# A change to a kernel

A Trainium2 kernel in raw Bass. Each change is traced through the code before it is run; then its result is given, and at the end why.

## The inputs

From the reference program:

~~~python
kernel_name = 'mk_lm_tower_d1_tok_ids2048_r4_e46c6d'
~~~

The reference program's inputs, by name, type and shape:

~~~text
x: int32 [16, 256]
L0_tok_emb_table: float32 [128, 512]
L0_tok_norm_weight: float32 [512]
L0_tok_proj_weight: float32 [512, 512]
L0_attn_Wq: float32 [512, 512]
L0_attn_Wk: float32 [512, 512]
L0_attn_Wv: float32 [512, 512]
L0_attn_Wo: float32 [512, 512]
L0_attn_gamma: float32 [32]
L0_attn_beta: float32 [32]
L0_ffn_SU_ug: float32 [512]
L0_ffn_SU_dp: float32 [2048]
L0_ffn_Wscale_ug: float32 [4096]
L0_ffn_Wscale_dp: float32 [512]
L0_ffn_W_up: float32 [2048, 512]
L0_ffn_W_gate: float32 [2048, 512]
L0_ffn_W_down: float32 [512, 2048]
~~~

## The kernel

This version passes the check below. Parts that the changes do not touch are left out, as marked.

~~~python
from contextlib import ExitStack
import concourse.bass as bass
from concourse import mybir
ALU = mybir.AluOpType
ACT = mybir.ActivationFunctionType
AX = mybir.AxisListType
F32 = mybir.dt.float32
F16 = mybir.dt.float16
I32 = mybir.dt.int32
U32 = mybir.dt.uint32
P = 128
SLOTS = 32
UNIT_SLOTS = 24
W_TOP = 2.0 ** 9
V_TOP = 2.0 ** 10
A_TOP = 2.0 ** 10
TINY = 1e-30
EXPONENT = 0x7F800000
def units_of_slot(s):
    if s < UNIT_SLOTS:
# ... lines 21 to 26 stand in the diff
    BATCH, SEQ = x.shape
    DH = gamma.shape[0]
    H = D // DH
    INTER = w_up.shape[0]
    DC = D // P
    FT = INTER // P
    T = 512
    NB = BATCH * SEQ // T
    QUADS = H // 4
    GROUPS = 2 * INTER // 512
    GU_UNITS = GROUPS * DC
    UNITS = GU_UNITS + FT
    PARAMS = 9 * 16
    assert VOCAB == P and SEQ == 256 and D == 512 and DH == 32 and FT == 16 and T == 2 * SEQ
    x_rows = x.rearrange("(n s) t -> n (s t)", s=2)
    x_cols = x.rearrange("(n s) (c p) -> n p (s c)", s=2, p=P)
    out_rows = out.rearrange("(n s) (c p) d -> n (s c) p d", s=2, p=P)
# ... lines 44 to 46 left out
    with ctx:
# ... lines 48 to 54 left out
        att = sb("att", [P, 2, H, P], F16)
# ... lines 56 to 63 left out
        xT = sb("xT", [P, 2, DC, T], F16)
        h1 = sb("h1", [P, 2, 4, D])
        oT = sb("oT", [P, 2, QUADS, T], F16)
        prod = sb("prod", [P, 2, T])
        p16 = sb("p16", [P, 2, 4, T], F16)
        cnt = sb("cnt", [P, T])
        onehotT = sb("onehotT", [P, T], F16)
        onehot = sb("onehot", [P, 4, P], F16)
        ids_b = sb("ids_b", [P, T], I32)
        ids_c = sb("ids_c", [P, 4], I32)
        ids_f = sb("ids_f", [P, 4])
        wide = sb("wide", [P, D])
# ... lines 76 to 83 stand in the diff
        mv = sb("mv", [P, 2])
# ... lines 85 to 87 left out
        su_u = sb("su_u", [P, DC])
        su_d = sb("su_d", [P, FT])
        ws_g = sb("ws_g", [P, 2 * FT])
        ws_d = sb("ws_d", [P, DC])
        sc = sb("sc", [P, 2 * FT])
        kap = sb("kap", [P, FT])
        vn = sb("vn", [P, 16])
        gl = sb("gl", [P, 8])
        k_o, k_d = gl[:, 0:1], gl[:, 1:2]
        raw = [hid[:, 0, 0:8, :].rearrange("p a b -> p (a b)").bitcast(F32),
# ... lines 98 to 107 stand in the diff
        g32 = wgu[:, :, :, :, :].rearrange("p a b c d -> p (a b c d)").bitcast(F32)
        d32 = wd[:, :, :, :].rearrange("p a b c -> p (a b c)").bitcast(F32)
# ... lines 110 to 114 left out
        xTf = d32[:, 4608:5120]
        qk = d32[:, 5120:6144]
# ... lines 117 to 122 stand in the diff
        GATE, UP = banks[0:2], banks[2:4]
        Y = banks[0:4]
        PICK = banks[4:6]
        COUNT = banks[7]
        HEADS = [banks[6 + i][:, 0:8 * (DH + 1)].rearrange("p (i d) -> p i d", d=DH + 1) for i in range(2)]
        WOUT = banks[6:8]
        TURN, HADA = banks[0:2], banks[2:4]
# ... lines 130 to 132 left out
        emb_ss emb_n t_ready t_copied vt_ready vt_copied proj_ready tok_ready x1_ready qkv_ready
# ... lines 134 to 140 stand in the diff
        wo_ready h1_done bn_done mv_done ve_done rstd_done xn_done xh_done xl_done
        flip_ready xT_done
        gate_ready up_ready silu_done a_done ah_done al_done y_ready y_done y_last_done""".split()
        S = {n: sem(n) for n in names}
# ... lines 145 to 147 left out
        def _(sp):
# ... lines 149 to 155 left out
            def gu_load(g):
                if g >= 3:
                    sp.wait_ge(S["turned"], 4 * (g - 2))
# ... lines 159 to 173 stand in the diff
                    sp.wait_ge(S["onehotT_ready"], n)
                    nc.sync.dma_start(ids_b[:, :], x_rows[bass.ds(n, 1), :].broadcast_to([P, T])).then_inc(S["ids_land"], 16)
                    sp.wait_ge(S["c_land"], 16)
# ... lines 177 to 179 left out
                for m in range(4):
                    sp.wait_ge(S["c_land"], 16)
                    if m < 3:
# ... lines 183 to 189 stand in the diff
            block_io(NB - 1, None)
            sp.wait_ge(S["stored"], 16 * 4 * NB)
            sp.wait_ge(S["h_stored"], 16)
        @block.gpsimd
        def _(pool):
            steps = [0]
            def link(ins):
                steps[0] += 1
                ins.then_inc(S["pool_step"], 1)
                pool.wait_ge(S["pool_step"], steps[0])
            link(nc.gpsimd.memset(mhalf[:, :], -0.5))
            def power(dst, src):
                return nc.gpsimd.tensor_tensor(dst, src, mhalf[:, 0:src.shape[1]], ALU.pow)
            def part(v):
                return v[:, :, 0:v.shape[2] * 5 // 8]
            def gu_mix(g, st):
                src, dst = (raw[g % 3], mixed) if st == 0 else (mixed, raw[g % 3])
                v, t = [x.rearrange("p (q a b) -> p q a b", a=2, b=P << st) for x in (src, dst)]
                if st == 0:
                    pool.wait_ge(S["gu_land%d" % (g % 3)], 16 * (g // 3 + 1))
                    if g:
                        pool.wait_ge(S["mixB_dve"], g)
                        pool.wait_ge(S["mixB_pool"], g)
                else:
                    pool.wait_ge(S["gu_rn"], g + 1)
                    pool.wait_ge(S["mixA_dve"], g + 1)
                    pool.wait_ge(S["mixA_pool"], g + 1)
                nc.gpsimd.tensor_tensor(part(t[:, :, 1, :]), part(v[:, :, 0, :]), part(v[:, :, 1, :]), ALU.subtract)\
                    .then_inc(S["mixA_pool" if st == 0 else "mixB_pool"], 1)
                if st == 1:
                    power(rn[:, 4 * g:4 * g + 4], ss[:, 4 * g:4 * g + 4]).then_inc(S["gu_pow"], 1)
# ... lines 221 to 233 left out
            power(red[:, 3:4], red[:, 2:3]).then_inc(S["wo_scale"], 1)
            gu_mix(0, 0)
# ... lines 236 to 293 stand in the diff
                    nc.gpsimd.tensor_tensor(x16[:, 1, :], wide[:, :], x16[:, 0, :], ALU.subtract)\
                        .then_inc(S["xl_done"], 1)
            def feed(b, s):
                if s < FT:
                    pool.wait_ge(S["ah_done"], FT * b + s + 1)
# ... lines 299 to 306 stand in the diff
                    attend(b + 1, s)
# ... lines 308 to 310 left out
        def _(dve):
            steps = [0]
            def link(ins):
                steps[0] += 1
                ins.then_inc(S["dve_step"], 1)
                dve.wait_ge(S["dve_step"], steps[0])
            def power_of_two(dst, src):
                return nc.vector.tensor_scalar(dst.bitcast(U32), src.bitcast(U32), EXPONENT, None, ALU.bitwise_and)
            def butterfly(t, v, done):
                k = v.shape[3] * 5 // 8
                nc.vector.tensor_tensor(t[:, :, 0, :], v[:, :, 0, :], v[:, :, 1, :], ALU.add)
                nc.vector.tensor_tensor(t[:, :, 1, k:], v[:, :, 0, k:], v[:, :, 1, k:], ALU.subtract).then_inc(done, 1)
            def gu_mix(g, st):
                src, dst = (raw[g % 3], mixed) if st == 0 else (mixed, raw[g % 3])
                v, t = [x.rearrange("p (q a b) -> p q a b", a=2, b=P << st) for x in (src, dst)]
                if st == 0:
                    dve.wait_ge(S["gu_land%d" % (g % 3)], 16 * (g // 3 + 1))
                    if g:
# ... lines 329 to 338 stand in the diff
            def gu_scale(g):
                c = slice(4 * g, 4 * g + 4)
# ... lines 341 to 352 stand in the diff
            dve.wait_ge(S["pow_given"], 1)
            nc.vector.scalar_tensor_tensor(embn, emb_s, stat[:, 1:2], nw_b, ALU.mult, ALU.mult).then_inc(S["emb_n"], 1)
            dve.wait_ge(S["wv_sq"], 4)
            nc.vector.tensor_scalar(vn[:, 0:4], vn[:, 12:16], TINY, None, ALU.max).then_inc(S["wv_ss"], 1)
            dve.wait_ge(S["wv_diag"], 1)
            link(power_of_two(vn[:, 4:8], vn[:, 4:8]))
# ... lines 359 to 365 stand in the diff
            dve.wait_ge(S["pow_given"], 2)
            nc.vector.tensor_scalar(h_tok, banks[7][:, :], stat[:, 3:4], None, ALU.mult).then_inc(S["tok_ready"], 1)
# ... lines 368 to 383 left out
            nc.vector.tensor_scalar(k_o, gl[:, 4:5], 2.0 ** -15 / V_TOP, None, ALU.mult).then_inc(S["wo_scale"], 1)
            nc.vector.memset(val[:, 0, :, DH:DH + 1], 1.0)
            nc.vector.memset(val[:, 1, :, DH:DH + 1], 0.0).then_inc(S["v_lo"], 1)
# ... lines 387 to 392 stand in the diff
            def wide_row(v, n):
                return v.rearrange("p (a d) -> p a d", a=1).broadcast_to([P, n, DH])
            for i in range(2):
                last = nc.vector.tensor_tensor(heads(qk[:, 512 * i:512 * i + 512]), heads(banks[2 + i][:, :]),
# ... lines 397 to 409 left out
            nc.vector.scalar_tensor_tensor(val[:, 1, :, 0:DH], heads(banks[4][:, :]), V_TOP, val[:, 0, :, 0:DH],
                                           ALU.mult, ALU.subtract)\
                .then_inc(S["v_lo"], 1)
# ... lines 413 to 418 stand in the diff
                                               ALU.mult, ALU.subtract).then_inc(S["wo_lo"], 1)
            att_v = att[:, :, :, :].rearrange("p l (q j) v -> p l j q v", j=4)
            for j in range(4):
# ... lines 422 to 428 stand in the diff
                link(nc.vector.tensor_scalar(ebound.bitcast(U32), ebound.bitcast(U32), 0x7FFFFFFF, None, ALU.bitwise_and))
                link(nc.vector.scalar_tensor_tensor(ebound, inv[:, 0:FT], float(D), ebound, ALU.mult, ALU.mult))
                link(nc.vector.tensor_tensor(ebound, inv[:, FT:2 * FT], ebound, ALU.mult))
                link(nc.vector.tensor_scalar(ebound, ebound, TINY, None, ALU.max))
                link(nc.vector.reciprocal(ebound, ebound))
# ... lines 434 to 486 stand in the diff
                    nc.vector.scalar_tensor_tensor(wgu[:, 1, u // 4, u % 4, :], HADA[u % 2][:, :], su_u[:, u % 4:u % 4 + 1],
                                                   wgu[:, 0, u // 4, u % 4, :], ALU.mult, ALU.subtract).then_inc(S["w_lo"], 1)
                else:
                    f = u - GU_UNITS
                    nc.vector.scalar_tensor_tensor(wd[:, 1, f, :], HADA[u % 2][:, :], su_e[:, f:f + 1],
                                                   wd[:, 0, f, :], ALU.mult, ALU.subtract).then_inc(S["w_lo"], 1)
# ... lines 493 to 505 left out
            def attend(n, s):
# ... lines 507 to 515 left out
                if s in (4, 8, 12, 16):
# ... lines 517 to 529 left out
                    for k in range(2):
                        last = nc.vector.tensor_tensor(
                            wide[:, 256 * k:256 * k + 256].rearrange("p (i d) -> p i d", d=DH), HEADS[k][:, :, 0:DH],
# ... lines 533 to 540 stand in the diff
                    row = h1[:, bass.ds(n % 2, 1), m, :].rearrange("p a d -> p (a d)")
# ... lines 542 to 556 left out
            def feed(b, s):
                if s < FT:
# ... lines 559 to 563 left out
                    nc.vector.scalar_tensor_tensor(a32[:, :], UP[s % 2][:, :], kap[:, s:s + 1], sg[:, :],
                                                   ALU.mult, ALU.mult).then_inc(S["a_done"], 1)
            def finish(b, m):
                i = 4 * b + m
# ... lines 568 to 581 stand in the diff
# ... lines 582 to 584 left out
                    if s in (20, 24, 28):
# ... lines 586 to 592 stand in the diff
                finish(NB - 1, m)
        @block.scalar
        def _(act):
# ... lines 596 to 604 left out
            def square_sum(dst, src, name):
                if squares:
# ... lines 607 to 613 stand in the diff
                act.wait_ge(S["gu_land%d" % (g % 3)], 16 * (g // 3 + 1))
                for i in range(4):
                    square_sum(ss[:, 4 * g + i:4 * g + i + 1], raw[g % 3][:, 512 * i:512 * i + 512], "gu_ss")
# ... lines 617 to 623 stand in the diff
# ... lines 624 to 640 left out
            nc.scalar.dma_start(h_table, h_tok).then_inc(S["h_stored"], 16)
            for u in range(10, 16):
                small_copy(u)
# ... lines 644 to 649 stand in the diff
            for k in range(DC):
                act.wait_ge(S["t_ready"], 17 + k)
                copy(wo_t[:, 0, k, :], TURN[k % 2][:, :], scale=vn[:, k:k + 1]).then_inc(S["wo_hi"], 1)
# ... lines 653 to 662 left out
            def turn_copy(u):
                act.wait_ge(S["turned"], u + 1)
                if u >= 2:
# ... lines 666 to 677 stand in the diff
                    f = u - GU_UNITS
                    if f == 0:
                        act.wait_ge(S["e_ready"], 3)
                    copy(wd[:, 0, f, :], HADA[u % 2][:, :], scale=su_e[:, f:f + 1]).then_inc(S["w_hi"], 1)
            def attend(n, s):
# ... lines 683 to 686 left out
                if s < H:
                    i = H * n + s
                    act.wait_ge(S["p_done"], i + 1)
# ... lines 690 to 715 stand in the diff
            def feed(b, s):
                if s < FT:
                    i = FT * b + s
                    act.wait_ge(S["gate_ready"], i + 1)
                    nc.scalar.activation(sg[:, :], GATE[s % 2][:, :], ACT.Silu, scale=sc[:, s:s + 1]).then_inc(S["silu_done"], 1)
                    act.wait_ge(S["a_done"], i + 1)
# ... lines 722 to 739 stand in the diff
                    attend(b + 1, s)
# ... lines 741 to 744 left out
        def _(pe):
            mm = nc.tensor.matmul
            def turn(bank, pieces, rights, done):
                for i in range(4):
                    if rights is None:
                        last = nc.tensor.transpose(bank[:, i * P:(i + 1) * P], pieces(i), ident)
                    else:
                        last = mm(bank[:, i * P:(i + 1) * P], pieces(i), rights(i), start=True, stop=True)
                last.then_inc(done, 1)
# ... lines 754 to 760 left out
            def small_unit(u):
                if u >= 2 and u < 18:
                    pe.wait_ge(S["t_copied"], u - 1)
                if u >= 18:
# ... lines 765 to 771 stand in the diff
# ... lines 772 to 804 left out
            def turn_unit(u):
                if u >= 2:
                    pe.wait_ge(S["turned_copied"], u - 1)
                else:
                    pe.wait_ge(S["wo_lo"], 3 + u)
                if u < GU_UNITS:
                    g, k = u // 4, u % 4
                    if k == 0:
                        pe.wait_ge(S["gu_diag"], g + 1)
# ... lines 814 to 830 stand in the diff
                    pe.wait_ge(S["w_lo"], u - 1)
                else:
                    pe.wait_ge(S["a_sq"], 4)
                mm(HADA[u % 2][:, :], hada, wt[:, u % 2, :], start=True, stop=True).then_inc(S["hada_ready"], 1)
            def attend(n, s):
                if s == 0:
# ... lines 837 to 841 left out
                    for i in range(2):
                        c = SEQ * i
# ... lines 844 to 862 stand in the diff
                        pe.wait_ge(S["count_copied"], n + 1)
                    for m in range(4):
                        for j in range(4):
                            for w, p in ((0, 0), (1, 0), (0, 1)):
                                first = m % 2 == 0 and j == 0 and w == 0 and p == 0
                                final = m % 2 == 1 and j == 3 and p == 1
# ... lines 869 to 876 stand in the diff
                        for m in range(4):
# ... lines 878 to 885 stand in the diff
                    bank = PICK[m % 2][:, :].bitcast(F16)
                    for i in range(2):
                        for k in range(DC):
# ... lines 889 to 896 stand in the diff
# ... lines 897 to 903 left out
            def feed(b, s):
# ... lines 905 to 920 left out
                else:
# ... lines 922 to 929 left out
                    for f in range(4 * part, 4 * part + 4):
                        last = split_mm(Y[m][:, :], [hid[:, l, f, c] for l in range(2)],
                                        [wd[:, l, f, :] for l in range(2)], f == 0, f == FT - 1)
                    if part == 3:
# ... lines 934 to 943 stand in the diff
# ... lines 944 to 956 left out
    ident = np.eye(P, dtype=np.float32)
# ... lines 958 to 980 left out
~~~

## The check

Each version is built for the chip and then run in the instruction-level simulator with its race detector on. The run must end, and the outputs must be finite and agree with the reference within bounds. A version can fail by a data race, a semaphore race, a deadlock, NaN or inf, wrong values, a read of memory that it has not written, or a refusal by the build. The simulator fills memory that was never written with NaN and refuses most reads of bytes that still belong to an earlier tile. The race detector takes semaphore waits and drains, with what follows from them, as order. Queue order serves between TensorE's matmuls and transposes, except in the row-tile case below; on another engine it does not order a compute instruction's write after an earlier compute instruction's read, whatever the distance. It also counts as data races, when nothing orders them, two engines on one PSUM bank and 32-partition quadrant, reads included; two matmuls from different row tiles of one tiling mode into one bank and quadrant; and two Pool instructions in which different Q7 cores both read or both write the same 16 partitions, the cores being counted from each operand's start partition. A wait on an engine's compute instruction covers its earlier compute instructions. Most reads of SBUF or PSUM bytes last written under another tensor's name are refused, padding included.

## Change 1, to the kernel above

~~~diff
--- before.py
+++ after.py
@@ -21,6 +21,14 @@
         g = s // 3
         return [[4 * g, 4 * g + 1], [4 * g + 2], [4 * g + 3]][s % 3]
     return [32 + 2 * (s - UNIT_SLOTS), 33 + 2 * (s - UNIT_SLOTS)]
+SUMS_AT = (4, 8, 12, 16)
+O_FLIP_AT = (5, 9, 13, 18)
+ROWS_AT = (18, 21, 24, 26)
+WO_AT = (19, 22, 25, 27)
+X_FLIP_AT = (22, 25, 27, 30)
+DOWN_MIX_AT = ((3, 0, 0), (4, 0, 1), (5, 0, 2), (6, 0, 3), (7, 1, 0), (8, 1, 1), (9, 1, 2), (10, 2, 0), (11, 2, 1),
+               (12, 3, 0), (13, 3, 1), (18, 1, 3), (19, 3, 2), (20, 3, 3), (21, 2, 2), (22, 2, 3))
+DOWN_SQUARES_AT = (3, 6, 9, 12)
 def tower(nc, x, emb, norm_w, proj_w, wq, wk, wv, wo, gamma, beta, su_ug, su_dp, wsc_ug, wsc_dp,
           w_up, w_gate, w_down, c_square, c_half, c_column, out):
     VOCAB, D = emb.shape
@@ -76,8 +84,8 @@
         sg = sb("sg", [P, T])
         x16 = sg[:, :].bitcast(F16).rearrange("p (l d) -> p l d", l=2)
         a32 = sb("a32", [P, T])
-        o_out = a32
         h_row = sb("h_row", [P, D])
+        o_out = [a32, a32, a32, h_row]
         o16 = h_row[:, :].bitcast(F16).rearrange("p (l d) -> p l d", l=2)
         zr = sb("zr", [P, 4, 4])
         bn = sb("bn", [P, 6])
@@ -98,10 +106,11 @@
                hid[:, 0, 8:16, :].rearrange("p a b -> p (a b)").bitcast(F32),
                hid[:, 1, 0:8, :].rearrange("p a b -> p (a b)").bitcast(F32)]
         mixed = hid[:, 1, 8:16, :].rearrange("p a b -> p (a b)").bitcast(F32)
-        down_tmp = p16[:, :, :, :].rearrange("p a b c -> p (a b c)").bitcast(F32)
         late = h1[:, 1, :, :].rearrange("p a b -> p (a b)")
         wt = late[:, 0:1024].rearrange("p (a b) -> p a b", a=2)
-        diag = late[:, 1024:1536].rearrange("p (a b) -> p a b", a=4)
+        v_diag, gu_diag, d_diag = [x.rearrange("p (a b) -> p a b", a=4) for x in
+                                   (late[:, 1024:1536], a32[:, :], prod[:, 0, :])]
+        gu_diags = [gu_diag, v_diag]
         ss, rn, rnp, inv = [late[:, 1792 + 32 * i:1824 + 32 * i] for i in range(4)]
         ebound, einv, su_e, ssd, st4, red = [late[:, 1920 + 16 * i:1936 + 16 * i] for i in range(6)]
         ident, hada = late[:, 1536:1664], late[:, 1664:1792]
@@ -117,6 +126,12 @@
         qk2 = d32[:, 6144:7168]
         gb = d32[:, 7168:7232]
         stat = d32[:, 7232:7360]
+        quarter = [d32[:, 2048 * i:2048 * i + 2048] for i in range(4)]
+        spare = xT[:, :, :, :].rearrange("p a b c -> p (a b c)").bitcast(F32)
+        down_path = [[quarter[0], quarter[1], quarter[0], quarter[1], quarter[3]],
+                     [quarter[2], quarter[1], quarter[2], quarter[1], raw[2]],
+                     [quarter[0], spare, quarter[0], quarter[1], raw[0]],
+                     [quarter[2], spare, quarter[2], quarter[1], mixed]]
         qkT = d32[:, 2048:3072]
         sq = small_raw[0]
         banks = [ctx.enter_context(nc.psum_tensor(f"bank{i}", [P, 512], F32)) for i in range(8)]
@@ -134,7 +149,7 @@
         feat_ready score_ready a_sq a_hi a_lo v_hi v_lo wo_hi wo_lo wo_scale
         wv_sq wv_ss wv_diag wo_sq pow_asked pow_given qk_turned qk_copied
         gu_ss gu_rn gu_pow gu_diag mixA_dve mixA_pool mixB_dve mixB_pool
-        turned turned_copied hada_ready w_hi w_lo
+        su_ready turned turned_copied hada_ready w_hi w_lo
         d_land0 d_land1 d_land2 d_land3 d_ss d_mix_dve d_mix_pool d_diag e_ready e_reduced
         onehotT_ready onehot_ready count_ready count_copied picked p_done ph_done pl_done
         heads_ready den_done rden_done o_done oh_done ol_done o_flipped oT_done
@@ -159,15 +174,29 @@
                 src = (w_gate if g < GROUPS // 2 else w_up)[512 * (g % (GROUPS // 2)):512 * (g % (GROUPS // 2)) + 512, :]
                 nc.sync.dma_start(raw[g % 3].rearrange("p (a b) -> p a b", a=4),
                                   src.rearrange("(c p) d -> p c d", p=P)).then_inc(S[f"gu_land{g % 3}"], 16)
-            for g in range(GROUPS):
+            def down_load(dt):
+                if dt == 0:
+                    sp.wait_ge(S["score_ready"], 1)
+                    sp.wait_ge(S["feat_ready"], 1)
+                    sp.wait_ge(S["v_lo"], 2)
+                    sp.wait_ge(S["h_stored"], 16)
+                if dt >= 2:
+                    for who in ("d_mix_dve", "d_mix_pool"):
+                        sp.wait_ge(S[who], 3 if dt == 2 else 7)
+                nc.sync.dma_start(down_path[dt][0], w_down[dt * P:(dt + 1) * P, :]).then_inc(S[f"d_land{dt}"], 16)
+            for g in range(3):
                 gu_load(g)
-                if g == 2:
-                    nc.sync.dma_start(ids_b[:, :], x_rows[0:1, :].broadcast_to([P, T])).then_inc(S["ids_land"], 16)
-                    nc.sync.dma_start(ids_c[:, :], x_cols[0, :, :]).then_inc(S["idc_land"], 16)
-            for dt, group in enumerate((5, 6, 7, 7)):
-                sp.wait_ge(S["turned"], 4 * (group + 1))
-                dst = [raw[2], raw[0], raw[1], mixed][dt]
-                nc.sync.dma_start(dst, w_down[dt * P:(dt + 1) * P, :]).then_inc(S[f"d_land{dt}"], 16)
+            nc.sync.dma_start(ids_b[:, :], x_rows[0:1, :].broadcast_to([P, T])).then_inc(S["ids_land"], 16)
+            nc.sync.dma_start(ids_c[:, :], x_cols[0, :, :]).then_inc(S["idc_land"], 16)
+            down_load(0)
+            down_load(1)
+            gu_load(3)
+            gu_load(4)
+            down_load(2)
+            gu_load(5)
+            down_load(3)
+            gu_load(6)
+            gu_load(7)
             def block_io(b, n):
                 if n is not None:
                     sp.wait_ge(S["c_land"], 16)
@@ -183,7 +212,7 @@
                         sp.wait_ge(S["y_done"], 3 * b + m + 1)
                     else:
                         sp.wait_ge(S["y_last_done"], b + 1)
-                    nc.sync.dma_start(out_rows[bass.ds(b, 1), m, :, :].rearrange("a p d -> (a p) d"), o_out[:, :])\
+                    nc.sync.dma_start(out_rows[bass.ds(b, 1), m, :, :].rearrange("a p d -> (a p) d"), o_out[m][:, :])\
                         .then_inc(S["stored"], 16)
             with sp.Fori(0, NB - 1) as b:
                 block_io(b, b + 1)
@@ -236,58 +265,63 @@
             gu_mix(0, 1)
             pool.wait_ge(S["pow_asked"], 4)
             power(stat[:, 96:128], stat[:, 64:96]).then_inc(S["pow_given"], 1)
-            def down_mix(dt):
-                pool.wait_ge(S[f"d_land{dt}"], 16)
-                pool.wait_ge(S["d_ss"], 4 * dt + 4)
-                pool.wait_ge(S["heads_ready"], QUADS)
-                pool.wait_ge(S["pl_done"], H)
-                bufs = [[raw[2], raw[0], raw[1], mixed][dt], down_tmp]
-                for st in range(4):
-                    k = 4 * dt + st
-                    if k:
-                        pool.wait_ge(S["d_mix_dve"], k)
-                        pool.wait_ge(S["d_mix_pool"], k)
-                    a, c = [bufs[(st + i) % 2].rearrange("p (q a b) -> p q a b", a=2, b=P << st) for i in (0, 1)]
-                    nc.gpsimd.tensor_tensor(part(c[:, :, 1, :]), part(a[:, :, 0, :]), part(a[:, :, 1, :]), ALU.subtract)\
-                        .then_inc(S["d_mix_pool"], 1)
-            def down_scale():
-                pool.wait_ge(S["e_ready"], 1)
-                link(nc.gpsimd.partition_all_reduce(red[:, 4:5], st4[:, 8:9], P, bass.bass_isa.ReduceOp.add))
-                nc.gpsimd.partition_all_reduce(red[:, 5:6], st4[:, 9:10], P, bass.bass_isa.ReduceOp.max)\
-                    .then_inc(S["e_reduced"], 1)
-                pool.wait_ge(S["e_ready"], 2)
-                power(red[:, 7:8], red[:, 6:7]).then_inc(S["e_reduced"], 1)
+            gu_mix(1, 0)
+            def down_mix(k):
+                _, dt, st = DOWN_MIX_AT[k]
+                if st == 0:
+                    pool.wait_ge(S[f"d_land{dt}"], 16)
+                if st == 1:
+                    pool.wait_ge(S["d_ss"], 4 * dt + 4)
+                if k:
+                    pool.wait_ge(S["d_mix_dve"], k)
+                    pool.wait_ge(S["d_mix_pool"], k)
+                if k >= 11:
+                    pool.wait_ge(S["turned"], 4 * (7 if (dt, st) == (2, 3) else 6))
+                if (dt, st) == (3, 3):
+                    pool.wait_ge(S["mixB_dve"], GROUPS)
+                    pool.wait_ge(S["mixB_pool"], GROUPS)
+                a, c = [x.rearrange("p (q a b) -> p q a b", a=2, b=P << st) for x in down_path[dt][st:st + 2]]
+                nc.gpsimd.tensor_tensor(part(c[:, :, 1, :]), part(a[:, :, 0, :]), part(a[:, :, 1, :]), ALU.subtract)\
+                    .then_inc(S["d_mix_pool"], 1)
+            def down_scale(step):
+                if step == 0:
+                    pool.wait_ge(S["e_ready"], 1)
+                    link(nc.gpsimd.partition_all_reduce(red[:, 4:5], st4[:, 8:9], P, bass.bass_isa.ReduceOp.add))
+                    nc.gpsimd.partition_all_reduce(red[:, 5:6], st4[:, 9:10], P, bass.bass_isa.ReduceOp.max)\
+                        .then_inc(S["e_reduced"], 1)
+                else:
+                    pool.wait_ge(S["e_ready"], 2)
+                    power(red[:, 7:8], red[:, 6:7]).then_inc(S["e_reduced"], 1)
             def prepare(s):
-                g = s // 3 + 1
-                if g < GROUPS and s % 3 < 2:
-                    gu_mix(g, s % 3)
-                if s in (21, 23):
-                    down_mix((s - 21) // 2)
-                if s == UNIT_SLOTS:
-                    down_mix(2)
-                    down_mix(3)
-                    down_scale()
+                g, step = (s + 1) // 3 + 1, (s + 1) % 3
+                if g < GROUPS and step < 2:
+                    gu_mix(g, step)
+                for k in range(len(DOWN_MIX_AT)):
+                    if DOWN_MIX_AT[k][0] == s:
+                        down_mix(k)
+                if s in (21, 22):
+                    down_scale(s - 21)
             def attend(n, s):
                 if s < H:
                     h = s
                     pool.wait_ge(S["ph_done"], H * n + h + 1)
                     nc.gpsimd.tensor_tensor(p16[:, 1, h % 4, :], prod[:, h % 2, :], p16[:, 0, h % 4, :], ALU.subtract)\
                         .then_inc(S["pl_done"], 1)
-                if s in (4, 8, 12, 16):
-                    q = s // 4 - 1
+                if s in SUMS_AT:
+                    q = SUMS_AT.index(s)
                     pool.wait_ge(S["oh_done"], QUADS * n + q + 1)
                     nc.gpsimd.tensor_tensor(o16[:, 1, :], wide[:, :], o16[:, 0, :], ALU.subtract)\
                         .then_inc(S["ol_done"], 1)
-                if s in (17, 19, 21, 23):
-                    m = (s - 17) // 2
+                if s in ROWS_AT:
+                    m = ROWS_AT.index(s)
                     pool.wait_ge(S["h_stored"], 16)
                     pool.wait_ge(S["o_flipped"], QUADS * n + QUADS)
                     pool.wait_ge(S["h1_done"], 4 * n + m)
                     nc.gpsimd.indirect_dma_start(h_row[:, :], None, h_table,
                                                  bass.IndirectOffsetOnAxis(ids_c[:, m:m + 1].bitcast(U32), axis=0))\
                         .then_inc(S["hrow_land"], 16)
-                if s in (18, 20, 22, 24):
-                    m = (s - 18) // 2
+                if s in WO_AT:
+                    m = WO_AT.index(s)
                     pool.wait_ge(S["ve_done"], 4 * n + m + 1)
                     power(rstd[:, :], ve[:, :]).then_inc(S["rstd_done"], 1)
                     pool.wait_ge(S["xh_done"], 4 * n + m + 1)
@@ -299,8 +333,8 @@
                     nc.gpsimd.tensor_tensor(hid[:, 1, s, :], a32[:, :], hid[:, 0, s, :], ALU.subtract)\
                         .then_inc(S["al_done"], 1)
             for s in range(SLOTS):
+                attend(0, s)
                 prepare(s)
-                attend(0, s)
             with pool.Fori(0, NB - 1) as b:
                 for s in range(SLOTS):
                     feed(b, s)
@@ -329,10 +363,10 @@
                         dve.wait_ge(S["mixB_dve"], g)
                         dve.wait_ge(S["mixB_pool"], g)
                     butterfly(t, v, S["mixA_dve"])
+                else:
                     c = slice(4 * g, 4 * g + 4)
                     dve.wait_ge(S["gu_ss"], 4 * g + 4)
                     nc.vector.tensor_scalar(ss[:, c], ss[:, c], TINY, None, ALU.max).then_inc(S["gu_rn"], 1)
-                else:
                     dve.wait_ge(S["mixA_dve"], g + 1)
                     dve.wait_ge(S["mixA_pool"], g + 1)
                     butterfly(t, v, S["mixB_dve"])
@@ -341,12 +375,12 @@
                 dve.wait_ge(S["gu_pow"], g + 1)
                 link(power_of_two(rnp[:, c], rn[:, c]))
                 nc.vector.reciprocal(inv[:, c], rnp[:, c])
-                if g:
-                    dve.wait_ge(S["turned"], 4 * g)
-                else:
+                if g > 1:
+                    dve.wait_ge(S["turned"], 4 * (g - 1))
+                elif g == 1:
                     dve.wait_ge(S["t_ready"], 16)
                 for i in range(4):
-                    last = nc.vector.tensor_scalar(diag[:, i, :], ident, rnp[:, 4 * g + i:4 * g + i + 1], None, ALU.mult)
+                    last = nc.vector.tensor_scalar(gu_diags[g % 2][:, i, :], ident, rnp[:, 4 * g + i:4 * g + i + 1], None, ALU.mult)
                 last.then_inc(S["gu_diag"], 1)
             dve.wait_ge(S["emb_ss"], 1)
             nc.vector.tensor_scalar(stat[:, 0:1], stat[:, 10:11], 1.0 / D, 1e-6, ALU.mult, ALU.add).then_inc(S["pow_asked"], 1)
@@ -359,7 +393,7 @@
             link(nc.vector.reciprocal(vn[:, 8:12], vn[:, 4:8]))
             dve.wait_ge(S["c_land"], 16)
             for rt in range(DC):
-                last = nc.vector.tensor_scalar(diag[:, rt, :], ident, vn[:, 4 + rt:5 + rt], None, ALU.mult)
+                last = nc.vector.tensor_scalar(v_diag[:, rt, :], ident, vn[:, 4 + rt:5 + rt], None, ALU.mult)
             last.then_inc(S["wv_diag"], 1)
             dve.wait_ge(S["emb_ss"], 2)
             nc.vector.tensor_scalar(stat[:, 2:3], stat[:, 11:12], 1.0 / D, 1e-6, ALU.mult, ALU.add).then_inc(S["pow_asked"], 1)
@@ -387,6 +421,7 @@
             gu_mix(0, 0)
             gu_mix(0, 1)
             dve.wait_ge(S["par_land"], PARAMS)
+            nc.vector.tensor_scalar(su_u[:, :], su_u[:, :], W_TOP, None, ALU.mult).then_inc(S["su_ready"], 1)
             dve.wait_ge(S["qkv_ready"], 1)
             def heads(v, n=2 * H):
                 return v.rearrange("p (h d) -> p h d", d=DH)
@@ -413,6 +448,7 @@
             dve.wait_ge(S["pow_given"], 4)
             nc.vector.tensor_tensor(heads(qk2), heads(qk), per_head(stat[:, 96:128]), ALU.mult).then_inc(S["feat_ready"], 1)
             gu_scale(0)
+            gu_mix(1, 0)
             for k in range(DC):
                 dve.wait_ge(S["wo_hi"], k + 1)
                 nc.vector.scalar_tensor_tensor(wo_t[:, 1, k, :], TURN[k % 2][:, :], vn[:, k:k + 1], wo_t[:, 0, k, :],
@@ -422,7 +458,6 @@
                 dve.wait_ge(S["a_hi"], j + 1)
                 nc.vector.scalar_tensor_tensor(att_v[:, 1, j, :, :], sq[:, j, :].rearrange("p (q v) -> p q v", v=P), 32.0,
                                                att_v[:, 0, j, :, :], ALU.mult, ALU.subtract).then_inc(S["a_lo"], 1)
-            link(nc.vector.tensor_scalar(su_u[:, :], su_u[:, :], W_TOP, None, ALU.mult))
             def down_bound():
                 link(nc.vector.scalar_tensor_tensor(sc[:, :], inv, 1.0 / (W_TOP * D ** 0.5), ws_g[:, :], ALU.mult, ALU.mult))
                 link(nc.vector.tensor_tensor(ebound, ws_g[:, 0:FT], ws_g[:, FT:2 * FT], ALU.mult))
@@ -434,53 +469,60 @@
                 link(power_of_two(ebound, ebound))
                 link(nc.vector.reciprocal(einv, ebound))
                 link(nc.vector.scalar_tensor_tensor(kap[:, :], ebound, 2.0 ** 15, sc[:, FT:2 * FT], ALU.mult, ALU.mult))
-            def down_mix(dt):
-                dve.wait_ge(S[f"d_land{dt}"], 16)
-                dve.wait_ge(S["d_ss"], 4 * dt + 4)
-                dve.wait_ge(S["heads_ready"], QUADS)
-                dve.wait_ge(S["pl_done"], H)
-                bufs = [[raw[2], raw[0], raw[1], mixed][dt], down_tmp]
-                for st in range(4):
-                    k = 4 * dt + st
-                    if k:
-                        dve.wait_ge(S["d_mix_dve"], k)
-                        dve.wait_ge(S["d_mix_pool"], k)
-                    a, c = [bufs[(st + i) % 2].rearrange("p (q a b) -> p q a b", a=2, b=P << st) for i in (0, 1)]
-                    butterfly(c, a, S["d_mix_dve"])
-            def down_scale():
-                link(nc.vector.reduce_sum(st4[:, 12:16], ssd.rearrange("p (a b) -> p a b", b=4), AX.X))
-                for _ in range(2):
-                    link(nc.vector.tensor_tensor(st4[:, 12:16], st4[:, 12:16], ws_d[:, :], ALU.mult))
-                nc.vector.reduce_sum(st4[:, 8:9], st4[:, 12:16], AX.X)
-                nc.vector.reduce_max(st4[:, 9:10], einv, AX.X).then_inc(S["e_ready"], 1)
-                dve.wait_ge(S["turned"], GU_UNITS)
-                for i in range(4):
-                    last = nc.vector.tensor_scalar(diag[:, i, :], ident, ws_d[:, i:i + 1], None, ALU.mult)
-                last.then_inc(S["d_diag"], 1)
-                dve.wait_ge(S["e_reduced"], 1)
-                link(nc.vector.tensor_tensor(red[:, 6:7], red[:, 5:6], red[:, 5:6], ALU.mult))
-                nc.vector.scalar_tensor_tensor(red[:, 6:7], red[:, 4:5], TINY, red[:, 6:7], ALU.max, ALU.mult)\
-                    .then_inc(S["e_ready"], 1)
-                dve.wait_ge(S["e_reduced"], 2)
-                link(power_of_two(gl[:, 3:4], red[:, 7:8]))
-                link(nc.vector.tensor_scalar(einv, einv, gl[:, 3:4], 2.0 ** 9, ALU.mult, ALU.mult))
-                link(nc.vector.tensor_tensor(su_e, einv, su_d[:, :], ALU.mult))
-                link(nc.vector.reciprocal(gl[:, 5:6], gl[:, 3:4]))
-                nc.vector.tensor_scalar(k_d, gl[:, 5:6], 2.0 ** -24 / INTER ** 0.5, None, ALU.mult).then_inc(S["e_ready"], 1)
+            def down_mix(k):
+                _, dt, st = DOWN_MIX_AT[k]
+                if st == 0:
+                    dve.wait_ge(S[f"d_land{dt}"], 16)
+                if st == 1:
+                    dve.wait_ge(S["d_ss"], 4 * dt + 4)
+                if k:
+                    dve.wait_ge(S["d_mix_dve"], k)
+                    dve.wait_ge(S["d_mix_pool"], k)
+                if k >= 11:
+                    dve.wait_ge(S["turned"], 4 * (7 if (dt, st) == (2, 3) else 6))
+                if (dt, st) == (3, 3):
+                    dve.wait_ge(S["mixB_dve"], GROUPS)
+                    dve.wait_ge(S["mixB_pool"], GROUPS)
+                a, c = [x.rearrange("p (q a b) -> p q a b", a=2, b=P << st) for x in down_path[dt][st:st + 2]]
+                butterfly(c, a, S["d_mix_dve"])
+            def down_scale(step):
+                if step == 0:
+                    dve.wait_ge(S["d_ss"], 4 * DC)
+                    link(nc.vector.reduce_sum(st4[:, 12:16], ssd.rearrange("p (a b) -> p a b", b=4), AX.X))
+                    for _ in range(2):
+                        link(nc.vector.tensor_tensor(st4[:, 12:16], st4[:, 12:16], ws_d[:, :], ALU.mult))
+                    nc.vector.reduce_sum(st4[:, 8:9], st4[:, 12:16], AX.X)
+                    nc.vector.reduce_max(st4[:, 9:10], einv, AX.X).then_inc(S["e_ready"], 1)
+                    dve.wait_ge(S["pl_done"], H)
+                    for i in range(4):
+                        last = nc.vector.tensor_scalar(d_diag[:, i, :], ident, ws_d[:, i:i + 1], None, ALU.mult)
+                    last.then_inc(S["d_diag"], 1)
+                elif step == 1:
+                    dve.wait_ge(S["e_reduced"], 1)
+                    link(nc.vector.tensor_tensor(red[:, 6:7], red[:, 5:6], red[:, 5:6], ALU.mult))
+                    nc.vector.scalar_tensor_tensor(red[:, 6:7], red[:, 4:5], TINY, red[:, 6:7], ALU.max, ALU.mult)\
+                        .then_inc(S["e_ready"], 1)
+                else:
+                    dve.wait_ge(S["e_reduced"], 2)
+                    link(power_of_two(gl[:, 3:4], red[:, 7:8]))
+                    link(nc.vector.tensor_scalar(einv, einv, gl[:, 3:4], 2.0 ** 9, ALU.mult, ALU.mult))
+                    link(nc.vector.tensor_tensor(su_e, einv, su_d[:, :], ALU.mult))
+                    link(nc.vector.reciprocal(gl[:, 5:6], gl[:, 3:4]))
+                    nc.vector.tensor_scalar(k_d, gl[:, 5:6], 2.0 ** -24 / INTER ** 0.5, None, ALU.mult).then_inc(S["e_ready"], 1)
             def prepare(s):
-                g = s // 3 + 1
+                g, step = (s + 1) // 3 + 1, (s + 1) % 3
                 if g < GROUPS:
-                    if s % 3 < 2:
-                        gu_mix(g, s % 3)
+                    if step < 2:
+                        gu_mix(g, step)
                     else:
                         gu_scale(g)
-                if s in (21, 23):
-                    down_mix((s - 21) // 2)
-                if s == UNIT_SLOTS:
+                for k in range(len(DOWN_MIX_AT)):
+                    if DOWN_MIX_AT[k][0] == s:
+                        down_mix(k)
+                if s == 20:
                     down_bound()
-                    down_mix(2)
-                    down_mix(3)
-                    down_scale()
+                if s in (21, 22, 23):
+                    down_scale(s - 21)
             def unit(u):
                 dve.wait_ge(S["w_hi"], u + 1)
                 if u < GU_UNITS:
@@ -533,8 +575,8 @@
                             zr[:, 2 * k:2 * k + 2, :].rearrange("p m (h a) -> p (m h) a", a=1).broadcast_to([P, 8, DH]),
                             ALU.mult)
                     last.then_inc(S["o_done"], 1)
-                if s in (18, 20, 22, 24):
-                    m = (s - 18) // 2
+                if s in WO_AT:
+                    m = WO_AT.index(s)
                     i = 4 * n + m
                     dve.wait_ge(S["wo_ready"], i + 1)
                     dve.wait_ge(S["hrow_land"], 16 * (i + 1))
@@ -568,14 +610,16 @@
                 dve.wait_ge(S["y_ready"], i + 1)
                 if m:
                     dve.wait_ge(S["stored"], 16 * i)
-                nc.vector.scalar_tensor_tensor(o_out[:, :], Y[m][:, :], k_d,
+                nc.vector.scalar_tensor_tensor(o_out[m][:, :], Y[m][:, :], k_d,
                                                h1[:, bass.ds(b % 2, 1), m, :].rearrange("p a d -> p (a d)"),
                                                ALU.mult, ALU.add).then_inc(S["y_done" if m < 3 else "y_last_done"], 1)
             ids(0)
             for s in range(SLOTS):
+                attend(0, s)
+                us = units_of_slot(s)
+                unit(us[0])
                 prepare(s)
-                attend(0, s)
-                for u in units_of_slot(s):
+                for u in us[1:]:
                     unit(u)
             with dve.Fori(0, NB - 1) as b:
                 for s in range(SLOTS):
@@ -586,7 +630,6 @@
                         finish(b, (s - 20) // 4)
                     attend(b + 1, s)
                 finish(b, 3)
-                dve.wait_ge(S["stored"], 64 * b + 64)
             for s in range(SLOTS):
                 feed(NB - 1, s)
             for m in range(4):
@@ -607,7 +650,7 @@
                     act.wait_ge(S[squares["last"]], squares[squares["last"]])
                 squares[name] = squares.get(name, 0) + 1
                 squares["last"] = name
-                nc.scalar.activation(a32[:, :], src, ACT.Square, accum_out=dst).then_inc(S[name], 1)
+                nc.scalar.activation(sg[:, :], src, ACT.Square, accum_out=dst).then_inc(S[name], 1)
             def copy(dst, src, **kw):
                 return nc.scalar.activation(dst, src, ACT.Copy, **kw)
             def gu_squares(g):
@@ -617,7 +660,7 @@
             def down_squares(dt):
                 act.wait_ge(S[f"d_land{dt}"], 16)
                 for i in range(4):
-                    src = [raw[2], raw[0], raw[1], mixed][dt]
+                    src = down_path[dt][0]
                     square_sum(ssd[:, 4 * dt + i:4 * dt + i + 1], src[:, 512 * i:512 * i + 512], "d_ss")
             act.wait_ge(S["e_land"], 32)
             square_sum(stat[:, 10:11], emb_s, "emb_ss")
@@ -644,6 +687,7 @@
             act.wait_ge(S["vt_ready"], 2)
             copy(xTf, banks[6][:, :]).then_inc(S["vt_copied"], 1)
             gu_squares(0)
+            gu_squares(1)
             act.wait_ge(S["qkv_ready"], 1)
             copy(val[:, 0, :, 0:DH], banks[4][:, :].rearrange("p (h d) -> p h d", d=DH), scale=V_TOP).then_inc(S["v_hi"], 1)
             act.wait_ge(S["wo_scale"], 5)
@@ -666,12 +710,13 @@
                     act.wait_ge(S["hada_ready"], u - 1)
                 copy(wt[:, u % 2, :], TURN[u % 2][:, :]).then_inc(S["turned_copied"], 1)
             def unit(u):
-                if u + 1 < UNITS and u + 1 != GU_UNITS:
+                if u + 1 < UNITS:
                     turn_copy(u + 1)
                 act.wait_ge(S["hada_ready"], u + 1)
                 if u == 0:
                     act.wait_ge(S["a_lo"], 4)
                     act.wait_ge(S["h_stored"], 16)
+                    act.wait_ge(S["su_ready"], 1)
                 if u < GU_UNITS:
                     copy(wgu[:, 0, u // 4, u % 4, :], HADA[u % 2][:, :], scale=su_u[:, u % 4:u % 4 + 1]).then_inc(S["w_hi"], 1)
                 else:
@@ -690,26 +735,28 @@
                     if s % 4 == 0:
                         act.wait_ge(S["heads_ready"], QUADS * n + s // 4)
                     copy(p16[:, 0, s % 4, :], prod[:, s % 2, :]).then_inc(S["ph_done"], 1)
-                if s in (4, 8, 12, 16):
-                    q = s // 4 - 1
+                if s in SUMS_AT:
+                    q = SUMS_AT.index(s)
                     act.wait_ge(S["o_done"], QUADS * n + q + 1)
+                    if q == 0 and not isinstance(n, int):
+                        act.wait_ge(S["stored"], 64 * n - 64)
                     copy(o16[:, 0, :], wide[:, :]).then_inc(S["oh_done"], 1)
-                if s in (5, 9, 13, 17):
-                    q = (s - 5) // 4
+                if s in O_FLIP_AT:
+                    q = O_FLIP_AT.index(s)
                     act.wait_ge(S["o_flipped"], QUADS * n + q + 1)
                     if q == 0:
                         act.wait_ge(S["wo_ready"], 4 * n)
                     copy(oT[:, :, q, :], banks[6][:, :].bitcast(F16).rearrange("p (l t) -> p l t", l=2))\
                         .then_inc(S["oT_done"], 1)
-                if s in (20, 22, 24, 26):
-                    m = (s - 20) // 2
+                if s in X_FLIP_AT:
+                    m = X_FLIP_AT.index(s)
                     act.wait_ge(S["flip_ready"], 4 * n + m + 1)
-                    if s == 20:
+                    if m == 0:
                         act.wait_ge(S["up_ready"], FT * n)
                     copy(xT[:, :, :, m * P:(m + 1) * P],
                          PICK[m % 2][:, :].bitcast(F16).rearrange("p (l k t) -> p l k t", l=2, t=P)).then_inc(S["xT_done"], 1)
-                if s in (18, 20, 22, 24):
-                    m = (s - 18) // 2
+                if s in WO_AT:
+                    m = WO_AT.index(s)
                     act.wait_ge(S["xn_done"], 4 * n + m + 1)
                     act.wait_ge(S["flip_ready"], 4 * n + m)
                     copy(x16[:, 0, :], wide[:, :]).then_inc(S["xh_done"], 1)
@@ -722,18 +769,18 @@
                     copy(hid[:, 0, s, :], a32[:, :]).then_inc(S["ah_done"], 1)
             turn_copy(0)
             for s in range(SLOTS):
-                if s < UNIT_SLOTS and s % 3 == 0 and s // 3 + 1 < GROUPS:
-                    gu_squares(s // 3 + 1)
-                if s in (21, 23):
-                    down_squares((s - 21) // 2)
-                if s == UNIT_SLOTS:
-                    down_squares(2)
-                    down_squares(3)
+                us = units_of_slot(s)
+                unit(us[0])
+                if s == WO_AT[0]:
+                    act.wait_ge(S["d_ss"], 4 * DC)
+                    act.wait_ge(S["gu_ss"], 4 * GROUPS)
                 attend(0, s)
-                if s == UNIT_SLOTS:
-                    turn_copy(GU_UNITS)
-                for u in units_of_slot(s):
+                for u in us[1:]:
                     unit(u)
+                if s % 3 == 2 and (s + 1) // 3 + 1 < GROUPS:
+                    gu_squares((s + 1) // 3 + 1)
+                if s in DOWN_SQUARES_AT:
+                    down_squares(DOWN_SQUARES_AT.index(s))
             with act.Fori(0, NB - 1) as b:
                 for s in range(SLOTS):
                     feed(b, s)
@@ -765,7 +812,7 @@
                     pe.wait_ge(S["wo_lo"], u - 17)
                 w = small_raw[u // 4]
                 k = u % 4
-                r = (lambda i: diag[:, i, :]) if u // 4 == 3 else None
+                r = (lambda i: v_diag[:, i, :]) if u // 4 == 3 else None
                 turn(TURN[u % 2], lambda i: w[:, i, k * P:(k + 1) * P], r, S["t_ready"])
             pe.wait_ge(S["p_land"], 16)
             for u in range(4):
@@ -814,17 +861,17 @@
                         pe.wait_ge(S["mixB_dve"], g + 1)
                         pe.wait_ge(S["mixB_pool"], g + 1)
                     turn(TURN[u % 2], lambda i: raw[g % 3][:, 512 * i + k * P:512 * i + (k + 1) * P],
-                         lambda i: diag[:, i, :], S["turned"])
+                         lambda i: gu_diags[g % 2][:, i, :], S["turned"])
                 else:
                     f = u - GU_UNITS
                     if f == 0:
                         pe.wait_ge(S["d_diag"], 1)
                         pe.wait_ge(S["d_mix_dve"], 16)
                         pe.wait_ge(S["d_mix_pool"], 16)
-                    turn(TURN[u % 2], lambda i: [raw[2], raw[0], raw[1], mixed][i][:, f * P:(f + 1) * P],
-                         lambda i: diag[:, i, :], S["turned"])
+                    turn(TURN[u % 2], lambda i: down_path[i][-1][:, f * P:(f + 1) * P],
+                         lambda i: d_diag[:, i, :], S["turned"])
             def unit(u):
-                if u + 1 < UNITS and u + 1 != GU_UNITS:
+                if u + 1 < UNITS:
                     turn_unit(u + 1)
                 pe.wait_ge(S["turned_copied"], u + 1)
                 if u >= 2:
@@ -844,19 +891,19 @@
                         mm(COUNT[:, c:c + SEQ], onehot[:, 2 * i, :], cum0, start=True, stop=False)
                         last = mm(COUNT[:, c + P:c + SEQ], onehot[:, 2 * i + 1, :], cum1, start=False, stop=True)
                     last.then_inc(S["count_ready"], 1)
-                if s < H:
-                    i = H * n + s
-                    if s == 0:
+                for h in (0, 1) if s == 0 else (s + 1,) if s + 1 < H else ():
+                    i = H * n + h
+                    if h == 0:
                         pe.wait_ge(S["onehotT_ready"], n + 1)
                         pe.wait_ge(S["a_lo"], 4)
-                    if s < 2:
+                    if h < 2:
                         pe.wait_ge(S["xT_done"], 4 * n)
                     if not (isinstance(n, int) and i < 2):
                         pe.wait_ge(S["p_done"], i - 1)
-                    mm(PICK[s % 2][:, :], att[:, 0, s, :], onehotT[:, :], start=True, stop=False)
-                    mm(PICK[s % 2][:, :], att[:, 1, s, :], onehotT[:, :], start=False, stop=True).then_inc(S["picked"], 1)
-                if s in (4, 8, 12, 16):
-                    q = s // 4 - 1
+                    mm(PICK[h % 2][:, :], att[:, 0, h, :], onehotT[:, :], start=True, stop=False)
+                    mm(PICK[h % 2][:, :], att[:, 1, h, :], onehotT[:, :], start=False, stop=True).then_inc(S["picked"], 1)
+                if s in SUMS_AT:
+                    q = SUMS_AT.index(s)
                     pe.wait_ge(S["pl_done"], H * n + 4 * q + 4)
                     pe.wait_ge(S["oT_done"], QUADS * n + q)
                     if q == 0:
@@ -869,8 +916,8 @@
                                 last = mm(HEADS[m // 2][:, 4 * (m % 2) + j, :], p16[:, p, j, m * P:(m + 1) * P],
                                           val[:, w, 4 * q + j, :], start=first, stop=final, skip_group_check=True)
                     last.then_inc(S["heads_ready"], 1)
-                if s in (5, 9, 13, 17):
-                    q = (s - 5) // 4
+                if s in O_FLIP_AT:
+                    q = O_FLIP_AT.index(s)
                     pe.wait_ge(S["ol_done"], QUADS * n + q + 1)
                     bank = banks[6][:, :].bitcast(F16)
                     for l in range(2):
@@ -878,8 +925,8 @@
                             c = (4 * l + m) * P
                             last = nc.tensor.transpose(bank[:, c:c + P], o16[:, l, m * P:(m + 1) * P], ident16)
                     last.then_inc(S["o_flipped"], 1)
-                if s in (20, 22, 24, 26):
-                    m = (s - 20) // 2
+                if s in X_FLIP_AT:
+                    m = X_FLIP_AT.index(s)
                     pe.wait_ge(S["xl_done"], 4 * n + m + 1)
                     if m >= 2:
                         pe.wait_ge(S["xT_done"], 4 * n + m - 1)
@@ -889,8 +936,8 @@
                             c = (DC * i + k) * P
                             last = nc.tensor.transpose(bank[:, c:c + P], x16[:, i, k * P:(k + 1) * P], ident16)
                     last.then_inc(S["flip_ready"], 1)
-                if s in (18, 20, 22, 24):
-                    m = (s - 18) // 2
+                if s in WO_AT:
+                    m = WO_AT.index(s)
                     if m == 0:
                         pe.wait_ge(S["oT_done"], QUADS * n + QUADS)
                         pe.wait_ge(S["wo_lo"], 4)
@@ -934,10 +981,10 @@
                         last.then_inc(S["y_ready"], 1)
             turn_unit(0)
             for s in range(SLOTS):
+                us = units_of_slot(s)
+                unit(us[0])
                 attend(0, s)
-                if s == UNIT_SLOTS:
-                    turn_unit(GU_UNITS)
-                for u in units_of_slot(s):
+                for u in us[1:]:
                     unit(u)
             with pe.Fori(0, NB - 1) as b:
                 for s in range(SLOTS):
~~~

### Trace

1. Hunks, in order.
 - Slot tables are added.
 - `o_out` becomes `[a32, a32, a32, h_row]`.
 - `diag` splits into `v_diag` (late), `gu_diag` (a32) and `d_diag` (prod[:,0]).
 - `down_tmp` is replaced by `quarter`, `spare` and `down_path`.
 - `su_ready` is new.
 - SP interleaves `down_load` with `gu_load`.
 - Pool and DVE shift `gu_mix` one slot early, spread 16 down mixes over slots, and split `down_scale`.
 - DVE moves `gu_rn` and drops the wait on `stored` 64*b+64.
 - ACT squares write `sg`, ACT gains a `stored` wait, and unit order changes.
 - PE picks one head ahead and turns unit 32 from unit 31.

2. Regions of `down_path`. `wd` is 16384 fp16, so `d32` is 8192 floats and there are four quarters of 2048. `xT` is 4096 fp16, so `spare` is 2048 floats. All sizes match a 128x512x4 tile.
 - k0..3 (dt0): q0→q1→q0→q1→q3.
 - k4..6 (dt1): q2→q1→q2→q1, and the result stays in q1.
 - k7,8 (dt2): q0→spare→q0.
 - k9,10 (dt3): q2→spare→q2.
 - k11: q1→raw2. k12,13: q2→q1→mixed. k14,15: q0→q1→raw0.
 No live data is overwritten. Each k waits for both engines at k.

3. Do the loads land on live bytes? dt2 loads q0 after count 3, and q0's last read is k2. dt3 loads q2 after count 7, and its last read is k6. The ACT squares read q0 or q2, and `if st == 1` waits `d_ss` 4*dt+4 before the source is rewritten. For dt0 and dt1, q2 holds `xTf` and `qk`, which `v_lo` 2 and `feat_ready` cover. q0's early contents are defined in omitted lines 110-114. SP waits for `score_ready`, `feat_ready`, `v_lo` and `h_stored`, and the printed lines show no reader outside those.

4. q1 holds `qkT`, and k0 writes it at slot 3. Pool reached slot 3 through `ph_done`, whose chain goes back to PE's `a_lo` 4 wait, so the scores are finished. q3 (`qk2`, `gb`, `stat`) is written at k3, later still.

5. raw and mixed. k11 waits `turned` 24, so raw2's groups 2 and 5 are done. k15 waits 28, so group 6 in raw0 is done. Group 7 sits in raw1, which is not touched. k13 waits for mixB 8 on both engines, so mixed is dead.

6. Does writing `wd` destroy dt0's result in q3? `wd[:,1,f]` occupies floats 4096+256f. For f=8 this is source columns 0 and 1, for f=12 columns 8 and 9, and for f=15 columns 14 and 15. The written columns are 2(f-8) and 2(f-8)+1, never above f, and `turned` for f precedes `w_hi` for f. Hi writes fall in q0 and q1, after PE's `d_mix_*` 16 waits. This closes.

7. The diagonals. Group g uses a32 when even and `v_diag` when odd. g=1 waits `t_ready` 16, and g≥2 waits `turned` 4*(g-1), so group g-2 is consumed. a32 is no longer the squares' scratch. `d_diag` waits `pl_done` 16, and each pl follows its ph, so both readers of prod are done. The first prod write of block 1 comes after DVE unit 47's `w_hi` 48.

8. `sg` is also `x16`. Squares end at slots 17 (g=7) and 12 (dt3). ACT waits `d_ss` 16 and `gu_ss` 32 at slot 19, before its first x16 write. `spare` is last read at k10 (slot 13), and xT is written at slot 22, after Pool's and DVE's slot-19 signals.

9. `gu_mix` counts. At s=0, (g,step) is (1,1), and (1,0) ran before the loop on both engines. s=1 scales 1, s=2 gives (2,0), s=18 gives (7,1), and s=19 scales 7. ACT squares g at slot 3g-4 and DVE waits for them at 3g-3. Pool's st 1 waits `gu_rn`, which DVE now gives before its own mixA waits, so there is no cycle. PE's turn_unit(4) at slot 2 needs `gu_diag` 2 from DVE slot 1.

10. SP order. gu_load(3) and gu_load(4) need turned 4 and 8 (by slot 4) and are used at slots 5 and 8. down_load(2) needs k2 (slot 5) and is used at slot 9. gu_load(5) needs turned 12 (slot 7) for slot 11. down_load(3) needs k6 (slot 9) for slot 12. gu_load(6) and gu_load(7) need turned 16 and 20 (slots 10 and 13) for slots 14 and 17. Every request is met earlier than its use.

11. The join at slot 23. PE unit(31) calls turn_unit(32), which needs `d_diag` (DVE slot 21) and both mixes at 16 (slot 22). DVE's unit(31) precedes prepare(23), but those signals are already out. Pool at slot 22 needs `xh_done` 2 from ACT slot 22, which needs `flip_ready` 1 from PE slot 22, ahead of WO there. `e_ready` 3 comes at DVE slot 23, and ACT needs it at slot 24. `e_ready`/`e_reduced` alternate across slots 21 to 23 without a circle.

12. Later X flips. ACT's WO m at slots 22, 25 and 27 waits `flip_ready` m, and flips m-1 sit at slots 22, 25 and 27, before WO in PE's code. No deadlock. The o flip at 18 precedes WO at 19. Rows at 21, 24 and 26 wait h1 of 19, 22 and 25.

13. Head lookahead. For h=s+1, PE waits `p_done` h-1, so head h-2 has left that PICK bank. In block n, h=0 and 1 both wait `xT_done` 4n. DVE at slot s then needs a pick PE issued at s-1. At slot 0, PE's unit(0) needs nothing from DVE's slot 0.

14. `h_row` as an output. finish(b,3) writes it after DVE's m=3 use. That use was an earlier read on the same engine, yet the later `rstd_done` wait covers `h1_done`. In body b+1, ACT waits `stored` 64(b+2)-64 = 64b+64 before writing o16. Pool's ol write and row DMA follow through `oh_done` and `o_flipped`.

15. The removed DVE wait. a32 is next written in feed(b+1,0), and finish(b,3) waited `stored` 16*(4b+3), covering stores 0..2. h1[b%2] is rewritten at slot 19 after `wo_ready`, whose chain contains ACT's `stored` wait. After the loop, store (NB-2,3) can overlap (NB-1,0) on one semaphore. The Trainium skill's DMA page warns that such sharing can satisfy a partial count. The next wait, 16*(4(NB-1)+1), is the total of both stores, so only full completion meets it.

16. Same-engine reads after writes. `su_u` lost its link, and DVE reads it in unit(0) after `w_hi`, which ACT gives after `su_ready`. `inv` of group 7 is read in down_bound at slot 20 after unit(27)'s `w_hi` 28. That chain passes turned 29 and `gu_diag` 8, which follow the reciprocal.

17. No fault is found in the printed lines. The riskiest access is the early DMA into `quarter[0]`, closed by SP's `score_ready` and `h_stored` waits as far as the layout is printed. Next is `h_row` as an output, closed by `act.wait_ge(S["stored"], 64 * n - 64)`. The forecast is a pass. The remaining doubt is a race with an unprinted reader of the first quarter.

Verdict before the run: it passes the check (chance of passing: 77 in 100).

### Result

The version passed the check.

## Why change 1 passed

A near version failed with a data race:

~~~text
RaceCondition: Single-core race (core 0)
READ(su_u) without proper synchronization with prior op WRITE(su_u) which is DVE instruction #58, but this READ is only synchronized with DVE instructions through #57.
Prior Instruction I-733 : DVE TensorScalarPtr out=[dt.float32@su_u_set:[[4, 128], [1, 4]]] in=[dt.float32@su_u_set:[[4, 128], [1, 4]], 512] op0=AluOpType.mult reverse0=False op1=AluOpType.bypass reverse1=False apply_transpose=False is_tensor_scalar_addr=False is_scalar_tensor_tensor=False is_tensor_tensor_scan=False negate_second_output=False  update:S[dve_step]++1
[cut]
~~~

From that version to this one (the hunks that bear on the fault; 2 others are left out):

~~~diff
--- before.py
+++ after.py
@@ -150,5 +150,5 @@
         wv_sq wv_ss wv_diag wo_sq pow_asked pow_given qk_turned qk_copied
         gu_ss gu_rn gu_pow gu_diag mixA_dve mixA_pool mixB_dve mixB_pool
-        turned turned_copied hada_ready w_hi w_lo
+        su_ready turned turned_copied hada_ready w_hi w_lo
         d_land0 d_land1 d_land2 d_land3 d_ss d_mix_dve d_mix_pool d_diag e_ready e_reduced
         onehotT_ready onehot_ready count_ready count_copied picked p_done ph_done pl_done
@@ -422,4 +422,5 @@
             gu_mix(0, 1)
             dve.wait_ge(S["par_land"], PARAMS)
+            nc.vector.tensor_scalar(su_u[:, :], su_u[:, :], W_TOP, None, ALU.mult).then_inc(S["su_ready"], 1)
             dve.wait_ge(S["qkv_ready"], 1)
             def heads(v, n=2 * H):
@@ -458,5 +459,4 @@
                 nc.vector.scalar_tensor_tensor(att_v[:, 1, j, :, :], sq[:, j, :].rearrange("p (q v) -> p q v", v=P), 32.0,
                                                att_v[:, 0, j, :, :], ALU.mult, ALU.subtract).then_inc(S["a_lo"], 1)
-            link(nc.vector.tensor_scalar(su_u[:, :], su_u[:, :], W_TOP, None, ALU.mult))
             def down_bound():
                 link(nc.vector.scalar_tensor_tensor(sc[:, :], inv, 1.0 / (W_TOP * D ** 0.5), ws_g[:, :], ALU.mult, ALU.mult))
@@ -717,4 +717,5 @@
                     act.wait_ge(S["a_lo"], 4)
                     act.wait_ge(S["h_stored"], 16)
+                    act.wait_ge(S["su_ready"], 1)
                 if u < GU_UNITS:
                     copy(wgu[:, 0, u // 4, u % 4, :], HADA[u % 2][:, :], scale=su_u[:, u % 4:u % 4 + 1]).then_inc(S["w_hi"], 1)
~~~

The easiest place to break was `su_u`. This change puts ACT's `unit(us[0])` ahead of `attend(0, s)`. In the kernel before it, ACT first ran `attend(0, 0)`, whose `p_done` wait needs DVE work issued after the linked multiply by `W_TOP`. That wait protected the read `scale=su_u[:, u % 4:u % 4 + 1]`. With the unit first, `act.wait_ge(S["a_lo"], 4)` is the latest DVE signal before the read, and it belongs to instructions issued before the multiply.

The near version kept the multiply after the `a_lo` loop, under `link(...)`. Only DVE waits on `dve_step`. The message says this: the write is DVE #58, with `update:S[dve_step]++1`, and the read is ordered only through #57, likely the fourth `a_lo` instruction. The reader is not named; it is likely ACT's copy in `unit(0)`.

The passing version multiplies right after `par_land`, increments `su_ready`, and ACT runs `act.wait_ge(S["su_ready"], 1)`. DVE's own later reads follow `w_hi`, which ACT gives after that wait.

The deciding rule comes from the message and the stated check: a wait on an engine's compute instruction covers that one and its earlier compute instructions, not a later one.

The trace in hindsight. The forecast was right. Step 16 decided the `su_u` case: it saw the lost link and closed it through `w_hi` and `su_ready`, though it did not say that moving ACT's unit ahead of `attend` took away the `p_done` wait that had covered the multiply. Recounted: `w_hi` 28 does pass `turned` 29 and `gu_diag` 8, and the body's wait is 64(b+2)-64 = 64b+64. Step 3 rested on the omitted early layout of the first quarter, and step 14 on an unprinted DVE wait on `rstd_done`. The pass settles both doubts for the simulator; a chip was not run.

To carry over. When a reordering moves a consumer engine's read ahead of other work, find which wait in that work covered the producer's write. A completion signal from an earlier instruction of the producer does not cover a later write that signals only its own engine's step semaphore.
